# A change to a kernel

A Trainium2 kernel in raw Bass. Each change is traced through the code before it is run; then its result is given, and at the end why.

## The inputs

From the reference program:

~~~python
kernel_name = 'mk_seq_postln_d4_jaxref_r8_dfb3c9'
~~~

The reference program's inputs, by name, type and shape:

~~~text
L0_attn_x: float32 [8, 256, 128]
L0_attn_ln1_g: float32 [128]
L0_attn_ln1_b: float32 [128]
L0_attn_in_proj_w: float32 [256, 128]
L0_attn_conv_x_w: float32 [128, 1, 4]
L0_attn_conv_x_b: float32 [128]
L0_attn_conv_z_w: float32 [128, 1, 4]
L0_attn_conv_z_b: float32 [128]
L0_attn_x_proj_w: float32 [40, 128]
L0_attn_dt_proj_w: float32 [128, 8]
L0_attn_dt_proj_b: float32 [128]
L0_attn_A_log: float32 [128, 16]
L0_attn_Dp: float32 [128]
L0_attn_out_proj_w: float32 [128, 256]
L0_attn_ln2_g: float32 [128]
L0_attn_ln2_b: float32 [128]
L0_attn_mlp_w1: float32 [512, 128]
L0_attn_mlp_b1: float32 [512]
L0_attn_mlp_w2: float32 [128, 512]
L0_attn_mlp_b2: float32 [128]
L0_ffn_w_ln1: float32 [128]
L0_ffn_w_ln2: float32 [128]
L0_ffn_W_kvd: float32 [128, 32]
L0_ffn_W_qd: float32 [128, 32]
L0_ffn_W_ku: float32 [32, 64]
L0_ffn_W_qu: float32 [32, 64]
L0_ffn_W_vu: float32 [32, 128]
L0_ffn_W_ropeq: float32 [32, 64]
L0_ffn_W_ropek: float32 [128, 64]
L0_ffn_W_o: float32 [128, 128]
L0_ffn_Wg_s: float32 [128, 128]
L0_ffn_Wu_s: float32 [128, 128]
L0_ffn_Wd_s: float32 [128, 128]
L0_ffn_Wg_r: float32 [7, 128, 128]
L0_ffn_Wu_r: float32 [7, 128, 128]
L0_ffn_Wd_r: float32 [7, 128, 128]
L0_ffn_W_router: float32 [128, 7]
L0_ffn_routing_bias: float32 [7]
L1_attn_Wq: float32 [256, 128]
L1_attn_Wk: float32 [256, 128]
L1_attn_Wv: float32 [256, 128]
L1_attn_Wo: float32 [128, 256]
L1_ffn_w1: float32 [512, 128]
L1_ffn_b1: float32 [512]
L1_ffn_w2: float32 [128, 512]
L1_ffn_b2: float32 [128]
L2_attn_Wkqv: float32 [16, 128, 264]
L2_attn_bkqv: float32 [16, 264]
L2_attn_Wp: float32 [128, 128]
L2_attn_bp: float32 [128]
L2_ffn_router_w: float32 [8, 128]
L2_ffn_w1: float32 [8, 256, 128]
L2_ffn_b1: float32 [8, 256]
L2_ffn_w2: float32 [8, 128, 256]
L2_ffn_b2: float32 [8, 128]
L3_attn_W_attn: float32 [3072, 128]
L3_attn_b_attn: float32 [3072]
L3_attn_W_proj: float32 [128, 1024]
L3_attn_b_proj: float32 [128]
L3_ffn_gate_w: float32 [8, 128]
L3_ffn_wg: float32 [8, 128, 176]
L3_ffn_wu: float32 [8, 128, 176]
L3_ffn_wd: float32 [8, 176, 128]
L3_ffn_swg: float32 [128, 352]
L3_ffn_swu: float32 [128, 352]
L3_ffn_swd: float32 [352, 128]
~~~

## The kernel

This version passes the check below. Parts that the changes do not touch are left out, as marked.

~~~python
from contextlib import ExitStack
import numpy as np
import concourse.bass as bass
from concourse import mybir
F32 = mybir.dt.float32
BF16 = mybir.dt.bfloat16
ALU = mybir.AluOpType
ACT = mybir.ActivationFunctionType
AX = mybir.AxisListType
NB, T, D = 8, 256, 128
NC, NT = 4, 16
CH = 512
NEG = -1.0e30
OUTSIDE = -3.0e38
TAKEN = -3.3e38
BUDGET = 51 - 1
ROUNDS = (BUDGET + 7) // 8
WEIGHTS = [
# ... lines 19 to 27 left out
    [("wq", 1024), ("wk", 1024), ("wv", 1024), ("bq", 8), ("bk", 8), ("bv", 8), ("wp", 1024), ("bp", 128)],
    [("rt", 8), ("wg", 1792), ("wu", 1792), ("wd", 1792)],
]
WMAX = max(sum(n for _, n in w) for w in WEIGHTS) + 32
# ... lines 32 to 38 stand in the diff
LANES = 3
ROUTED = (1, 5, 7)
LANE = {0: 0, 1: 1, 2: 2, 3: 2}
PREP = -1
def places(entries):
    at, out = 0, {}
    for name, n in entries:
        out[name] = (at, n)
        at += n
# ... lines 48 to 78 stand in the diff
    "0.y": {"b": (1, 2, 1)}, "0.m": {"T": (3, 4, 1)}, "0.h": {"b": (0, 1, 1)},
    "0.o": {"b": (0, 1, 1)},
    "1.n": {"T": (0, 1, 1)}, "1.kq": {"b": (0, 1, 1), "c": (0, 1, 1)}, "1.v": {"b": (0, 1, 1)},
    "1.wo": {"b": (0, 1, 1)}, "1.m": {"T": (4, 5, 1)}, "1.rt": {"b": (0, 1, 1)}, "1.up": {"b": (0, 1, 1), "c": (0, 2, 1)},
# ... lines 83 to 100 left out
BEGIN = (2, 2)
THIRDS = {1: 5, 4: 5, 6: 4}
# ... lines 103 to 110 stand in the diff
for _b in range(2):
    HELD["2.o", 4 * _b] = [("O", 0, ("2.y", _b, 0), 4, 1), ("Q", 0, ("2.y", _b, 0), 4, 1)]
for _u in range(UNITS):
    HELD["1.sc", _u] = [(f"S{j}", 0, ("1.ex", 2 * _u + j // 2, 0), 1, 1) for j in range(4)]
# ... lines 115 to 130 left out
KINDS = sorted({k for e in EMITS.values() for k in e} | {"km_a", "km_v", "dA", "hc_v", "hc_g"})
def emits(name, n, g):
    if name == "0.hc":
        return {"hc_v" if g == "V" else "hc_g": (0, 1)}
# ... lines 135 to 145 stand in the diff
    return TILED.get((x.name, x.at), TILED.get(x.name, "F"))
def last_reader(i):
    return 4 * (i // 4) + 2 + i % 4 // 2
def stage_steps(s, c):
    out = []
    def add(name, n=0, *needs):
        out.append((name, n, needs))
# ... lines 153 to 183 left out
    if s == 0:
# ... lines 185 to 193 left out
        for q in range(16):
            by = "0.rb" if c == BEGIN[0] and q < BEGIN[1] else "0.rp"
            if by == "0.rb":
                if q == 0:
# ... lines 198 to 207 stand in the diff
            add("0.hc", q, ("0.st", q))
        for k in range(4):
# ... lines 210 to 327 left out
        self.i, self.free, self.full, self.done = i, free, full, done
# ... lines 329 to 331 left out
        self.parts, self.at = parts_of(name, n), 0
# ... lines 333 to 336 left out
        before = None
# ... lines 338 to 381 left out
    full, done, uses, close = [0] * 8, [0] * 8, {}, {}
    table, tiles = "e", "F"
# ... lines 384 to 416 left out
        more = 0.0
# ... lines 418 to 423 left out
        for role, last, fulls, gives in opened(x):
# ... lines 425 to 463 left out
    def wait_ge(self, sem, n):
        if n > self.seen.get(id(sem), 0):
            self.seen[id(sem)] = n
            self.e.wait_ge(sem, n)
# ... lines 468 to 473 left out
    def last(self):
        return self.sem, self.n
ROOM = 10912
def network(nc, x, ws, cf, cb, rep, rws, out):
    with ExitStack() as ctx:
# ... lines 479 to 482 left out
        order, uses = order_of_steps()
        counts = count_results(order)
        bank = [ctx.enter_context(nc.psum_tensor(f"bank{i}", [128, 512], F32)) for i in range(8)]
        full = [sem(f"full{i}") for i in range(8)]
        done = [sem(f"done{i}") for i in range(8)]
        has = {k: sem("has_" + k) for k in KINDS}
# ... lines 489 to 492 left out
        d_ew, d_er = [sem(f"d_ew{c}") for c in range(NC)], [sem(f"d_er{c}") for c in range(NC)]
# ... lines 494 to 497 left out
        W = [sb(f"W{i}", [128, (4520, WMAX + 1024)[i]], F32) for i in range(2)]
# ... lines 499 to 511 left out
        def cst(name, rows=128):
            a, n = cmap[name]
            return CF[0:rows, a:a + n]
# ... lines 515 to 517 left out
        def wt(s, name, lo=0, hi=128):
            a, n = wmaps[s][name]
            a += W_AT.get(s, 0)
            return W[W_IN[s]][lo:hi, a:a + n]
# ... lines 522 to 524 left out
        def st(c, at, n):
# ... lines 526 to 536 left out
        def ring0(c, q):
            return ar(c, 3640 + (q % STATES) * 512, 512)
# ... lines 539 to 545 stand in the diff
            i, lane = q % STATES, LANE[c]
            earlier = sum(LANE[k] == lane for k in range(c)) * len(range(i, 16, STATES))
            by_pe = lane == LANE[BEGIN[0]] and i < BEGIN[1]
            return d_rp[lane][i], 16 * (earlier + q // STATES + 1 - by_pe)
        def s1(c, k):
            return ar(c, k * 512, 512)
# ... lines 552 to 560 left out
        def tiles_of(s, c, g):
            px, k = pexp(s, c, g // 3), g % 3
            at = [j * 384 + 256 for j in range(4)] if k == 2 else [(2 * k + j) * 384 + i * 128 for j in range(2) for i in range(2)]
# ... lines 564 to 572 left out
        def yt(s, c):
            return s1(c, 8) if s == 1 else ar(c, 2080, 512)
        def hidden(s, c, n):
            k = n % HIDDEN[s]
            return ar(c, 6144 + k * 1024, 1024) if s == 5 else ar(c, (8736 if s == 1 else 8192) + k * 512, 512)
# ... lines 578 to 586 stand in the diff
        def spread(s, c):
            return d_er[c], 16 * {1: 1, 5: 2, 7: 6}[s]
# ... lines 589 to 598 left out
        def s3(c, k):
            return ar(c, k * 512, 512)
# ... lines 601 to 612 left out
        def head0(c, n):
            return ar(c, 5728 + n * 512, 512)
# ... lines 615 to 623 left out
        def u(role, name, c, n=0):
            return uses[role, name, c, n]
        def filled(x):
            return full[x.i], x.full
# ... lines 628 to 631 left out
        def after(kind, name, c, n=0, less=0):
            return has[kind], counts[kind, name, c, n] - less
# ... lines 634 to 653 left out
        def values(s, c, u, j, kt):
# ... lines 655 to 657 left out
            at = ((b * 2 + kt) * 4 + m) * 128 + 32 * j
            return vz(s, c)[:, at:at + 32]
        def values_in(s, c, t):
            v3 = vz(s, c)[:, t * 512:t * 512 + 544].rearrange("p (r x) -> p r x", x=136)[:, :, 0:128]
# ... lines 662 to 671 left out
        def _(e):
# ... lines 673 to 676 left out
            def load_w(s):
                n, at = ws[s].shape[1], W_AT.get(s, 0)
                e.dma_start(W[W_IN[s]][:, at:at + n], ws[s]).then_inc(d_w[s], 16)
# ... lines 680 to 694 left out
            for name, s, c, n, _ in order["D"]:
                if name == "0.wr":
                    on.wait_ge(*after("du", "0.du", c))
                    e.dma_start(rep[c], step0(c, 1)).then_inc(d_wr[c], 16)
                elif name == "0.rp":
                    g = group0(n)
                    on.wait_ge(d_wr[c], 16)
                    if n >= STATES:
                        y = uses["Y", "0.ac", c, 0]
                        on.wait_ge(full[y.i], y.full - 3 + (n - STATES) // 4)
                    e.dma_start(ring0(c, n), rep[c][8 * g:8 * g + 8, :].unsqueeze(0).to_broadcast([16, 8, 512])
# ... lines 706 to 716 stand in the diff
                                ).then_inc(d_er[c], 16)
                    if s == 7:
                        w2 = w.rearrange("(m i) t -> i m t", i=2)
                        for i in range(2):
                            e.dma_start(to[48 * i:48 * i + 48, 4096:6144].rearrange("p (m t) -> p m t", m=4),
                                        w2[i].unsqueeze(0).to_broadcast([48, 4, 512])).then_inc(d_er[c], 16)
                        ones = cf[0, cmap["one"][0]:cmap["one"][0] + 128]
                        e.dma_start(to[96:128, 4096:6144].rearrange("p (m t) -> p m t", m=16),
                                    ones.unsqueeze(0).unsqueeze(0).to_broadcast([32, 16, 128])).then_inc(d_er[c], 16)
# ... lines 726 to 733 left out
            e.wait_ge(d_out, 16 * NC)
        @block.tensor
        def _(e):
            on = Waits(e)
            def mm(o, lhsT, rhs, start=True, stop=True):
                return e.matmul(o, lhsT, rhs, start=start, stop=stop, skip_group_check=True)
# ... lines 740 to 758 left out
            for name, s, c, n, p in order["P"]:
# ... lines 760 to 783 left out
                elif name == "0.in":
                    b, ps = first(name, c, n)
                    on.wait_ge(*emptied(u("T", "0.n", c)))
                    on.wait_ge(*after("taps", "0.w", PREP))
# ... lines 788 to 800 left out
                elif name == "0.dt":
                    b, ps = first(name, c)
                    on.wait_ge(*emptied(u("b", "0.f", PREP)))
                    on.wait_ge(*emptied(u("b", "0.in", c, 0)))
                    mm(ps[:, :], wt(0, "dtw"), s0(c, 6)).then_inc(full[b.i], 1)
# ... lines 806 to 815 stand in the diff
                    b = uses["Y", "0.ac", c, 0]
# ... lines 817 to 824 left out
                elif name == "0.y":
                    b, ps = first(name, c)
                    on.wait_ge(*emptied(uses["Y", "0.ac", c, 0]))
                    on.wait_ge(*emptied(u("b", "0.in", c, 1)))
                    for j in range(4):
                        js = slice(j * 128, (j + 1) * 128)
# ... lines 831 to 837 left out
                elif name in ("0.o", "3.o"):
                    b, ps = first(name, c)
                    hid = [s0(c, 4 + k) if s == 0 else s3(c, k) for k in range(4)]
                    w2 = wt(0, "w2") if s == 0 else bw3[:, 512:1024]
# ... lines 842 to 860 left out
                elif name == "1.v":
# ... lines 862 to 865 left out
                    for j in range(4):
                        js = slice(j * 128, (j + 1) * 128)
                        ins = mm(ps[:, js], s1(c, 1)[:, js], wt(1, "wv"))
                    ins.then_inc(full[b.i], 1)
                elif name == "1.sc":
                    bb, m = unit_of(1, n)
                    t0 = bb * 256
# ... lines 873 to 885 left out
                elif name == "4.ex":
                    bb, m = unit_of(4, n // 2)
                    t0, k = bb * 256, cols_(4, c)
# ... lines 889 to 916 left out
                elif name in ("1.pv", "4.pv"):
                    bb, m = unit_of(s, n)
# ... lines 919 to 940 left out
                elif name == "1.wo":
                    b, ps = first(name, c)
                    on.wait_ge(*emptied(uses["Y", "1.pv", c, 0]))
                    for j in range(4):
                        js = slice(j * 128, (j + 1) * 128)
                        ins = mm(ps[:, js], yt(1, c)[:, js], wt(1, "wo"))
                    ins.then_inc(full[b.i], 1)
                elif name in ("1.rt", "5.r", "7.r"):
# ... lines 949 to 952 left out
                    for j in range(4):
                        ins = mm(ps[:, j * 8:j * 8 + 8], xt[:, j * 128:(j + 1) * 128], wt(s, "rt"))
                    ins.then_inc(full[b.i], 1)
                elif name in ("1.wt", "5.wt", "7.wt"):
# ... lines 957 to 964 stand in the diff
                    for (b, ps), w in ((first(name, c, n), "wg"), (second(name, c, n), "wu")):
                        mm(ps[:, :], wt(s, w)[:, n * 128:(n + 1) * 128], xt).then_inc(full[b.i], 1)
                elif name in ("1.dn", "5.dn", "7.dn"):
                    o, h = uses["out", name, c, 0], hidden(s, c, n)
                    on.wait_ge(*free(o))
                    if n < SHARED[s]:
                        on.wait_ge(*emptied(u("c", f"{s}.up", c, n)))
                    else:
                        on.wait_ge(*after("gw", f"{s}.gw", c, n))
                    for j in range(4):
                        for f in range(1 + (s == 5)):
                            k = n * 2 + f if s == 5 else n
                            ins = mm(bank[o.i][:, j * 128:(j + 1) * 128], h[:, f * 512 + j * 128:f * 512 + (j + 1) * 128],
                                     wt(s, "w2" if s == 5 else "wd")[:, k * 128:(k + 1) * 128], n + j + f == 0, n == BLOCKS[s] - 1)
                    ins.then_inc(full[o.i], 1)
                elif name == "5.bb":
                    o = uses["out", "5.dn", c, 0]
                    on.wait_ge(*emptied(u("T", "5.wt", c)))
                    for j in range(4):
                        js = slice(j * 128, (j + 1) * 128)
                        ins = mm(bank[o.i][:, js], turned(5, c)[:, js], wt(5, "b2", 0, 8), False, True)
                    ins.then_inc(full[o.i], 1)
                elif name == "2.t":
                    lhs = cols_(2, c)[:, n * 128:(n + 1) * 128]
                    b, ps = first(name, c, n)
# ... lines 990 to 997 left out
                elif name == "2.h":
                    bb, x, two = n // 2, n % 2, [u(k, name, c, n) for k in "SR"]
                    for b in two:
                        on.wait_ge(*free(b))
                    for j in range(2):
                        on.wait_ge(*emptied(u("T", "2.u", c, 2 * bb + j)))
                    t0 = bb * 256
# ... lines 1005 to 1010 left out
                elif name == "2.o":
                    bb, h = n // 4, n % 4
# ... lines 1013 to 1030 left out
                elif name == "2.z":
# ... lines 1032 to 1034 left out
                    for j in range(4):
                        for h in range(2):
                            t0 = (j * 2 + h) * 128
# ... lines 1038 to 1078 left out
                elif name == "4.r":
                    b, ps = first(name, c)
                    on.wait_ge(*emptied(u("b", "4.a", PREP)))
# ... lines 1082 to 1084 left out
                elif name == "4.qk":
                    b, ps = first(name, c, n)
                    h = n % 4 * 4 + n // 4
                    on.wait_ge(*emptied(u("b", "4.g", PREP, n % 4)))
                    mm(ps[:, :], wt(4, "wq")[:, h * 128:(h + 1) * 128], cols_(4, c)).then_inc(full[b.i], 1)
                elif name == "4.w":
                    b, ps = first(name, c)
                    on.wait_ge(*emptied(uses["Y", "4.pv", c, 0]))
                    for j in range(4):
                        js = slice(j * 128, (j + 1) * 128)
                        ins = mm(ps[:, js], yt(4, c)[:, js], wt(4, "wp"))
                    ins.then_inc(full[b.i], 1)
                elif name == "5.up":
                    for b, ps, f in ((*first(name, c, n), 0), (*second(name, c, n), 1)):
                        at = (n * 2 + f) * 128
                        mm(ps[:, :], wt(5, "w1")[:, at:at + 128], cols_(5, c)).then_inc(full[b.i], 1)
# ... lines 1101 to 1103 left out
                elif name == "6.s" and p == 0:
                    b = u("S", name, c, n)
                    on.wait_ge(*free(b))
# ... lines 1107 to 1114 stand in the diff
                    on.wait_ge(*emptied(u("S", name, c, n)))
                    S, ps = sc6(c, n, 0), bank[b2.i]
                    mm(ps[:, 0:128], cst("low"), S[:, 0:128])
                    mm(ps[:, 128:384], cst("low"), S[:, 128:384], True, False)
                    mm(ps[:, 128:256], cst("one")[:, 0:128], S[:, 0:128], False, True).then_inc(full[b2.i], 1)
                elif name == "6.qk":
                    bb, m = unit_of(6, n)
# ... lines 1122 to 1126 left out
                elif name == "6.v":
                    b, ps = first(name, c, n)
                    bb, m = unit_of(6, n)
# ... lines 1130 to 1134 left out
                elif name == "6.o":
                    o = uses["out", "6.o", c, 0]
                    bb, m = unit_of(6, n)
                    if n == 0:
                        on.wait_ge(*free(o))
                    on.wait_ge(*emptied(u("Y", "6.pv", c, n)))
# ... lines 1141 to 1148 left out
        def _(e):
# ... lines 1150 to 1159 left out
            def evict(b, o, a):
                on.wait_ge(*filled(b))
                act(o, a, ACT.Copy).then_inc(done[b.i], 1)
# ... lines 1163 to 1172 left out
            for name, s, c, n, p in order["A"]:
# ... lines 1174 to 1275 left out
                elif name in ("1.ex", "4.ex", "6.ex"):
# ... lines 1277 to 1288 left out
                    ins.then_inc(has["ex"], 1)
# ... lines 1290 to 1294 left out
                elif name in ("1.tr", "4.tr", "6.tr"):
                    b = u("T", name, c, n)
                    if n >= THIRDS[s]:
                        on.wait_ge(*summed(s, c, (n - THIRDS[s]) // 3))
# ... lines 1299 to 1309 stand in the diff
                        on.wait_ge(*shared_out(s, c, n - HIDDEN[s]))
                    on.wait_ge(*filled(b))
# ... lines 1312 to 1327 left out
                elif name == "2.z":
                    for h in range(2):
                        b = u("TR"[h], name, c)
                        on.wait_ge(*filled(uses["Q", "2.o", c, 4]))
# ... lines 1332 to 1335 left out
                elif name == "3.h":
                    b = u("b", name, c, n)
                    on.wait_ge(*filled(b))
                    act(s3(c, n), bank[b.i][:, :], ACT.Gelu, bias=wt(3, "b1")[:, n:n + 1]).then_inc(done[b.i], 1)
# ... lines 1340 to 1342 left out
                elif name == "4.qk":
                    b, h = u("b", name, c, n), n % 4 * 4 + n // 4
                    if n >= 5:
                        on.wait_ge(*filled(u("S1", "4.ex", c, last_reader(n - 5))))
                    on.wait_ge(*emptied(u("b", "4.a", PREP)))
                    on.wait_ge(*filled(b))
# ... lines 1349 to 1355 stand in the diff
                        b = u("bc"[f], name, c, n)
                        if n >= HIDDEN[5]:
# ... lines 1358 to 1361 left out
                elif name == "6.p" and n == 1:
                    b = u("b", name, c, n)
                    on.wait_ge(*filled(b))
                    act(head0(c, 1), bank[b.i][:, :], ACT.Identity, bias=wt(6, "bk")[:, 0:1]).then_inc(done[b.i], 1)
                elif name == "6.qk":
                    b, m = u("c", name, c, n), unit_of(6, n)[1]
                    if n >= 2:
                        on.wait_ge(*filled(u("S1", "6.ex", c, 2 * n - 3)))
# ... lines 1370 to 1381 left out
        def _(e):
            on, own = Waits(e), Own(v_own)
            def tt(o, a, b, op):
                return e.tensor_tensor(o, a, b, op)
            def ts(o, a, s1_, s2_, op0, op1=None):
                return e.tensor_scalar(o, a, s1_, s2_, op0, op1) if op1 is not None else e.tensor_scalar(o, a, s1_, None, op0)
            def stt(o, a, s, b, op0, op1):
                return e.scalar_tensor_tensor(out=o, in0=a, scalar=s, in1=b, op0=op0, op1=op1)
            def reduce(o, a, op, negate=False):
                return e.tensor_reduce(o, a, AX.X, op, negate=negate)
# ... lines 1392 to 1400 left out
            def layer_norm(c, src, negate=True):
# ... lines 1402 to 1407 left out
                ts(st(c, 32, 4).rearrange("p (j t) -> p j t", t=1), mv[:, :, 1:2], 1e-5, None, ALU.add).then_inc(has["ve"], 1)
            def rms_norm(c, src):
# ... lines 1410 to 1415 left out
                tt(st(c, 32, 4).rearrange("p (j t) -> p j t", t=1), q3, mv[:, :, 1:2], ALU.add).then_inc(has["ve"], 1)
            def rms_inverse(name, c):
# ... lines 1418 to 1420 left out
                e.reciprocal(st(c, 52, 4), st(c, 48, 4)).then_inc(has["inv"], 1)
            def layer_apply(name, c, s, src, o):
                on.wait_ge(*after("rstd", name, c, s))
                for j in range(4):
                    js = slice(j * 128, (j + 1) * 128)
                    ins = ts(o[:, js], src[:, js], st(c, 24 + 2 * j, 1), st(c, 40 + j, 1), ALU.subtract, ALU.mult)
                return ins
            def v3(a):
# ... lines 1429 to 1448 stand in the diff
            on.wait_ge(d_c, 16)
            begun = set()
            for name, s, c, n, p in order["V"]:
# ... lines 1452 to 1506 left out
                elif name == "0.dr":
                    ex, dd = s0(c, 13), s0(c, 15)
# ... lines 1509 to 1578 left out
                elif name in ("1.ex", "4.ex", "6.ex"):
                    unit, h = n // 2, n % 2
                    bb, m = unit_of(s, unit)
# ... lines 1582 to 1625 left out
                elif name == "1.wo":
# ... lines 1627 to 1629 left out
                    tt(s1(c, 3), bank[b.i][:, :], rows(1, c), ALU.add).then_inc(done[b.i], 1)
                elif name == "1.m" and p == 0:
                    on.wait_ge(*emptied(u("b", "1.wo", c)))
                    rms_norm(c, s1(c, 3))
                elif name == "1.m":
                    b = u("T", name, c)
                    on.wait_ge(*filled(b))
# ... lines 1637 to 1659 stand in the diff
                    on.wait_ge(*emptied(b))
                    on.wait_ge(*filled(b2))
                    tt(h, bank[b2.i][:, :], h, ALU.mult).then_inc(done[b2.i], 1)
                elif name in ("1.e", "5.e", "7.e"):
# ... lines 1664 to 1666 left out
                    tt(to, bank[o.i][:, :], res, ALU.add).then_inc(done[o.i], 1)
# ... lines 1668 to 1672 left out
                elif name == "2.r" and p == 0:
                    sq, sm = wk2(c, n)[:, 1024:1536], wk2(c, n)[:, 1536:1568]
                    on.wait_ge(*after("sq", name, c, n))
                    reduce(sm[:, 0:8], sq.rearrange("p (h d) -> p h d", d=64), ALU.add).then_inc(has["ss"], 1)
                elif name == "2.r":
                    sm = wk2(c, n)[:, 1536:1568]
# ... lines 1679 to 1682 left out
                    e.reciprocal(v2(c)[:, n * 4:(n + 1) * 4, 64:65], norms2(c, n)[:, 4:8].unsqueeze(2)).then_inc(has["sn"], 1)
# ... lines 1684 to 1737 left out
                elif name == "4.a" and p == 0:
                    tt(pre[:, 16:32], wt(4, "bq"), wt(4, "bk"), ALU.mult).then_inc(has["qb"], 1)
                elif name == "4.a":
                    b = u("b", name, c)
                    on.wait_ge(*filled(b))
                    ts(pre[:, 32:80], bank[b.i][:, 0:48], SCALE4, None, ALU.mult).then_inc(done[b.i], 1)
                elif name == "4.r":
                    b = u("b", name, c)
                    on.wait_ge(*emptied(u("b", "4.a", PREP)))
                    on.wait_ge(*filled(b))
                    tt(row4(c).rearrange("p (i h) -> p i h", i=4), bank[b.i][:, 0:64].rearrange("p (i h) -> p i h", i=4),
                       pre[:, 64:80].unsqueeze(1).to_broadcast([128, 4, 16]), ALU.add).then_inc(done[b.i], 1)
                elif name == "4.qk":
                    b, h = u("b", name, c, n), n % 4 * 4 + n // 4
                    if n >= 5:
                        on.wait_ge(*filled(u("S1", "4.ex", c, last_reader(n - 5))))
                    on.wait_ge(*emptied(u("b", "4.a", PREP)))
                    on.wait_ge(*filled(b))
                    ts(q4(c, n), bank[b.i][:, :], SCALE4, pre[:, 32 + h:33 + h], ALU.mult, ALU.add).then_inc(done[b.i], 1)
                elif name == "4.w":
                    b = u("b", name, c)
                    on.wait_ge(*filled(b))
                    on.wait_ge(*after("x4", "4.x", c))
# ... lines 1761 to 1814 stand in the diff
                    stt(sc6(c, n, 0), bank[b.i][:, 0:384], 0.0, cst("relum"), ALU.max, ALU.mult).then_inc(done[b.i], 1)
                elif name == "6.s":
                    b2 = u("C", name, c, n)
                    on.wait_ge(*filled(b2))
                    stt(sc6(c, n, 1), bank[b2.i][:, 0:384], -1.0, cst("outm"), ALU.mult, ALU.add).then_inc(done[b2.i], 1)
                elif name == "6.m":
                    r, bb = n // 2, n % 2
                    R, N, m8 = sc6(c, bb, 0), sc6(c, bb, 1), sc6(c, bb, 2, 16)
                    src, k = N if r == 0 else R, BUDGET - 8 * r
                    if r == 0:
                        on.wait_ge(*emptied(u("C", "6.s", c, bb)))
# ... lines 1826 to 1836 left out
                elif name == "6.b":
                    R, N = sc6(c, n, 0), sc6(c, n, 1)
# ... lines 1839 to 1841 left out
                    tt(R, R, N, ALU.add).then_inc(has["bias"], 1)
# ... lines 1843 to 1900 left out
                    e.tensor_tensor(h, h, w, ALU.mult).then_inc(has["gw"], 1)
# ... lines 1902 to 1960 left out
def wide(a, rows=128):
    out = np.zeros((128, a.shape[1]), np.float32)
    out[0:a.shape[0]] = a
    return out
# ... lines 1965 to 1968 left out
def row(a, k=1):
    return wide(np.tile(a.reshape(1, -1), (1, k)))
def lay_out(i):
    g = lambda p: (lambda n: np.asarray(i[p + n]))
    out = []
    L = g("L0_attn_")
# ... lines 1975 to 1982 left out
    L = g("L0_ffn_")
    def heads(a, at, rot=False):
# ... lines 1985 to 2001 left out
    out.append({"ln1": cols(L("w_ln1")), "ln2": cols(L("w_ln2")),
# ... lines 2003 to 2005 left out
                "rb": np.tile(np.append(L("routing_bias"), np.float32(0.0)).reshape(1, 8), (128, 4)),
                "wg": cat(L("Wg_r"), L("Wg_s")), "wu": cat(L("Wu_r"), L("Wu_s")), "wd": cat(L("Wd_r"), L("Wd_s"))})
    L = g("L1_attn_")
    out.append({"wqkv": np.concatenate([L("Wq").T, L("Wk").T, L("Wv").T], 1), "wo": fold(L("Wo").T, 2)})
    L = g("L1_ffn_")
    out.append({"w1": fold(L("w1"), 4), "w2": L("w2"), "b1": cols(L("b1")), "b2": row(L("b2"))})
    L = g("L2_attn_")
    W, B = L("Wkqv"), L("bkqv")
    flat_ = lambda a: a.transpose(1, 0, 2).reshape(128, -1)
    turn = lambda a: a.transpose(2, 0, 1).reshape(128, -1)
    out.append({"wk": turn(W[:, :, 0:128]), "wq": turn(W[:, :, 128:256]), "wv": flat_(W[:, :, 256:264]),
                "bk": B[:, 0:128].T, "bq": B[:, 128:256].T, "bv": cols(B[:, 256:264]), "wp": L("Wp"),
                "bp": row(L("bp"))})
    L = g("L2_ffn_")
    out.append({"rt": L("router_w").T, "w1": L("w1").transpose(2, 0, 1).reshape(128, -1), "b1": cols(L("b1")),
                "w2": L("w2").reshape(8, 128, 2, 128).transpose(3, 0, 2, 1).reshape(128, -1), "b2": wide(L("b2"))})
    L = g("L3_attn_")
    W, B = L("W_attn").T, L("b_attn")
    out.append({"wq": W[:, 0:1024], "wk": W[:, 1024:2048], "wv": W[:, 2048:3072], "bq": cols(B[0:1024]),
                "bk": cols(B[1024:2048]), "bv": cols(B[2048:3072]), "wp": fold(L("W_proj").T, 8),
                "bp": row(L("b_proj"))})
    L = g("L3_ffn_")
    def up(a, sh):
# ... lines 2029 to 2040 left out
        packed.append(np.ascontiguousarray(np.concatenate([d[n] for n, _ in entries], 1)))
    return packed
def constants():
# ... lines 2044 to 2056 left out
    relum = np.concatenate([(q < p) & (q != 0), (q != 0) & (p >= 0), q < p], 1).astype(np.float32)
    outm = np.concatenate([(q > p), np.zeros((128, 128), bool), q > p], 1).astype(np.float32) * np.float32(OUTSIDE)
    outm[outm == 0] = 0.0
    offd = np.concatenate([(q != p), np.ones((128, 128), bool), q != p], 1).astype(np.float32) * np.float32(NEG)
    d = {"ident": f(np.eye(128)), "cosk": cos, "sink": sin, "cosq": cos * sc, "sinq": sin * sc, "low": low,
         "stm": np.concatenate([tri, np.ones((128, 128), np.float32), tri], 1), "relum": relum,
# ... lines 2063 to 2069 stand in the diff
    cb = np.concatenate([b[n] for n, _ in CONSTB], 1).astype(np.float32)
    cb = (np.ascontiguousarray(cb).view(np.uint32) >> 16).astype(np.uint16)
    return cf, cb
def kernel(**inputs):
# ... lines 2074 to 2086 left out
    rws = nc.dram_tensor("rws", (len(ROUTED) * NC, 8, CH), F32).ap()
# ... lines 2088 to 2090 left out
~~~

## The check

Each version is built for the chip and then run in the instruction-level simulator with its race detector on. The run must end, and the outputs must be finite and agree with the reference within bounds. A version can fail by a data race, a semaphore race, a deadlock, NaN or inf, wrong values, a read of memory that it has not written, or a refusal by the build. The simulator fills memory that was never written with NaN and refuses most reads of bytes that still belong to an earlier tile.

## Change 1, to the kernel above

~~~diff
--- before.py
+++ after.py
@@ -32,7 +32,7 @@
 W_AT = {3: WMAX - 1160, 2: WMAX}
 W_IN = {0: 0, 4: 0, 6: 0, 1: 1, 2: 1, 3: 1, 5: 1, 7: 1}
 CONSTS = [("ident", 128), ("mhalf", 20), ("one", 128), ("rows8", 128), ("cosk", 256), ("sink", 256), ("cosq", 256), ("sinq", 256), ("low", 128),
-          ("stm", 384), ("relum", 384), ("outm", 384), ("offd", 384), ("hm", 4)]
+          ("stm", 384), ("relum", 384), ("outm", 384), ("offd", 384), ("hm", 4), ("half", 1)]
 FIRST = 148
 FIRST0 = 1816
 CONSTB = [("mask", 384)]
@@ -48,31 +48,31 @@
     return out, at
 PARTS = {
     "0.a": "V.16 A.10 V.08", "0.n": "V1.43 G1.02 V1.12 P.46 A.70", "0.rb": "P.87", "0.in": "P3.43 A.67", "0.w": "V1.16",
-    "0.bc": "P1.73 A1.12", "0.wr": "D1.3", "0.rp": "D1.5", "0.da": ("P.89 A.74", "A.70", "A.70", "A.70"),
+    "0.bc": "P1.73 A1.12", "0.wr": "D1.3", "0.rp": "D1.5", "0.da": ("P.87 A.74", "A.70"),
     "0.dt": "P.87 A2.35 V.43", "0.ln": "A.63", "0.dr": "V2.25", "0.du": "V1.40", "0.f": "P.25 A.28", "0.st": "V1.33", "0.hc": "V.72|G1.30", "0.db": "G1.27", "0.ac": "P.88",
     "0.y": "V.68 P1.80 V.62", "0.m": "V1.68 G1.25 A1.62 P.45 A.74", "0.h": "P.87 A.65", "0.o": "P3.59 V.70",
     "0.e": "V1.72 G1.65 V.85 A1.61", "1.r": "A1.61", "1.n": "P.45 A.63", "1.vz": "G1.83", "1.kq": "P1.73 V1.31 G1.20", "1.v": "P.91 A.72",
     "1.km": ("A1.28", "V.96"), "1.sc": "P.67", "1.ex": "V1.13 A1.77", "1.nm": "V.13 G1.61", "1.tr": "P.45 A.55|V.64",
     "1.pv": "P.67", "1.y": "A.57|V.66", "1.wo": "P.91 V.66", "1.m": "V1.60 G1.05 V.35 A1.24 P.45 V1.32",
-    "1.rt": "P.82 V.17 A.20 V3.30", "1.up": "P1.73 A.56 V.64", "1.wt": "P.42 A.56", "1.gw": "G1.30", "1.e": "V.64",
+    "1.rt": "P.82 V.17 A.20 V3.30", "1.up": "P1.73 A.56 V.64", "1.wt": "P.13 A.24", "1.gw": "G1.30", "1.e": "V.64",
     "1.dn": "P.90", "2.t": "P1.31 A1.52 V.71", "2.u": "P.45 A.55", "2.r": "G1.08 V.68 G1.64 V.62 G.62",
     "2.h": "P.67 V1.06", "2.o": "P.68", "2.y": "V1.50", "2.z": "P.88 A1.0 P1.80 V.67", "3.p": "V4.40 G2.60 P.46 A.55",
     "3.h": "P.87 A.64", "3.o": "P3.58 V.69", "4.vz": "G1.77", "4.a": "V.09 P12.35 V.21", "0.b": "P.27 A.28",
     "3.b": "P.27 A.28", "4.b": "P.5 A.25", "6.b2": "P2.05 A.26", "1.a": "P1.0 V.25 A.62", "0.x": "G2.60", "3.x": "G1.28",
     "4.x": "G1.28", "6.x": "G1.27", "4.g": "P.90 A.55", "4.r": "P.81 V.20", "load": "D14.0", "4.v": "P.90 V.85",
     "4.qk": "P.87 A.66|V.70", "4.ex": "P1.31 V1.14 G.45 A1.77", "4.nm": "V.13 G1.61", "4.tr": "P.45 A.55|V.64", "4.pv": "P.67",
-    "4.y": "A.57|V.66", "4.w": "P.91 V.69", "5.r": "P.82 V1.40 A.22 V2.45", "5.wt": "P.42 A.55", "5.bb": "P.9",
+    "4.y": "A.57|V.66", "4.w": "P.91 V.69", "5.r": "P.82 V1.40 A.22 V2.45", "5.wt": "P.45 A.55", "5.bb": "P.9",
     "5.gw": "G2.36", "5.e": "V.67", "5.up": "P1.73 A1.27", "5.dn": "P1.80", "6.p": ("P.87 V.74", "P.87 A.66"),
     "6.s": "P.66 V.55 P.88 V.54", "6.a": "V.07", "6.m": "V1.33", "6.b": "V1.49", "6.qk": "P1.73 V.66 A.81",
     "6.v": "P.87 A.57|V.66", "6.ex": "P.66 V1.16 A1.77", "6.nm": "V.13 G1.61", "6.tr": "P.45 A.55|V.64",
     "6.pv": "P1.31 A.56|V.66", "6.o": "P.90", "6.e": "V.69", "7.r": "P.82 V.83 A.21 V4.00", "7.up": "P1.73 A.58 V.66",
-    "7.wt": "P.42 A.59", "7.gw": "G1.28", "7.dn": "P.90", "7.e": "V.64", "ew": "D2.0", "er": "D9.0",
+    "7.wt": "P.13 A.24", "7.gw": "G1.28", "7.dn": "P.90", "7.e": "V.64", "ew": "D2.0", "er": "D9.0",
     "f": "V1.70 G1.29 A1.61 P.45 A.57|V.66", "g": "V1.42 G1.02 V1.07",
 }
 TABLE = {"0.a": "e", "0.in": "s", "0.dt": "e", "0.ln": "n", "0.da": "e", "0.h": "g", "1.ex": "e", "1.rt": "e", "1.up": "s", "2.t": "e", "3.h": "g",
          "4.ex": "e", "5.r": "e", "5.up": "g", "6.ex": "e", "7.r": "e", "7.up": "s"}
 TILED = {"0.da": "r", "0.rb": "r", "1.sc": "r", "5.bb": "r", "0.f": "r", "0.b": "r", "3.b": "r", "1.a": "r", "0.ac": "c", "1.pv": "c", "4.pv": "c",
-         "1.wt": "c", "5.wt": "c", "7.wt": "c", "2.h": "q", "6.ex": "q", ("6.s", 0): "q", "6.pv": "d"}
+         "2.h": "q", "6.ex": "q", "6.pv": "d"}
 HOP = {"P": 0.25, "A": 0.15, "V": 0.15, "G": 0.15, "D": 2.0}
 OPENS = {
     "0.n": {"T": (3, 4, 1)}, "0.in": {"b": (0, 1, 1)}, "0.bc": {"b": (0, 1, 1), "c": (0, 1, 1)}, "0.dt": {"b": (0, 1, 1)}, "0.f": {"b": (0, 1, 1)},
@@ -103,8 +103,9 @@
 HELD = {("0.ac", 0): [("Y", 0, ("0.y", 0, 0), 4, 1)], ("1.pv", 0): [("Y", 0, ("1.y", 0, 0), 8, 1)],
         ("4.pv", 0): [("Y", 0, ("4.y", 0, 0), 8, 1)], ("6.o", 0): [("out", 0, ("6.e", 0, 0), 8, 1)]}
 BLOCKS, SHARED, HIDDEN = {1: 8, 5: 8, 7: 14}, {1: 1, 5: 0, 7: 2}, {1: 4, 5: 4, 7: 5}
-for _q in range(0, 16, 4):
-    HELD["0.da", _q] = [("ABCD"[_k], 0, ("0.st", _q + _k, 0), 1, 1) for _k in range(4)]
+for _q in range(16):
+    if _q % 2 == 0:
+        HELD["0.da", _q] = [("A", 0, ("0.st", _q, 0), 1, 1), ("B", 0, ("0.st", _q + 1, 0), 1, 1)]
 HELD["0.rb", 0] = [("bc"[_q], 0, ("0.st", _q, 0), 1, 1) for _q in range(BEGIN[1])]
 for _s in BLOCKS:
     HELD[f"{_s}.dn", 0] = [("out", 0, (f"{_s}.e", 0, 0), BLOCKS[_s] + (_s == 5), 1)]
@@ -135,11 +136,11 @@
     if name == "1.km":
         return {"km_v": (0, 1)} if n else {"km_a": (0, 1)}
     if name == "0.da":
-        return {"dA": (n % 4 == 0, 1)}
+        return {"dA": (1 - n % 2, 1)}
     return EMITS.get(name, {})
 def parts_of(name, n):
     t = PARTS[name]
-    t = t[n % len(t)] if isinstance(t, tuple) else t
+    t = t[n % 2] if isinstance(t, tuple) else t
     both = [x.split("|") for x in t.split()]
     return [("".join(y[0] for y in x), float(x[0][1:]), float(x[-1][1:])) for x in both]
 def tiled(x):
@@ -198,10 +199,10 @@
                     add(by, 0, ("0.du", 0))
             else:
                 add(by, q, ("0.wr", 0), *([("0.ac", (q - STATES) // 4)] if q >= STATES else []))
-            if q % 4:
+            if q % 2:
                 add("0.da", q, ("0.da", q - 1))
             else:
-                add("0.da", q, ("0.du", 0), ("0.a", 0, PREP), *([("0.st", q - 3)] if q >= 4 else []))
+                add("0.da", q, ("0.du", 0), ("0.a", 0, PREP), *([("0.st", q - 2)] if q >= 2 else []))
             if by == "0.rp":
                 add("0.db", q, (by, q), ("0.bc", 0))
             add("0.st", q, ("0.da", q), ("0.db", q) if by == "0.rp" else (by, 0), ("0.bc", 0), *([("0.st", q - 1)] if q else []))
@@ -539,7 +540,7 @@
         def group0(q):
             return q % 4 * 4 + q // 4
         def decays0(c, q):
-            return uses["ABCD"[q % 4], "0.da", c, q - q % 4]
+            return uses["AB"[q % 2], "0.da", c, q - q % 2]
         def by_pe(c, q):
             return c == BEGIN[0] and q < BEGIN[1]
         def repeated(c, q):
@@ -578,9 +579,11 @@
         def shares_at(s, c):
             return ar(c, 4608 if s == 1 else 2048, (BLOCKS[s] - SHARED[s]) * 512)
         def turned(s, c):
-            return (s1(c, 0) if s == 1 else s3(c, 2))[0:8, :]
+            return s3(c, 2)[0:8, :] if s == 5 else (s1(c, 0) if s == 1 else s3(c, 2))[:, 0:128]
+        def slot(s, c, k):
+            return router(s, c).rearrange("p (j x) -> p j x", x=32)[:, :, 8 * k:8 * k + 8]
         def router(s, c):
-            return (s1(c, 7) if s == 1 else s3(c, 0))[:, 32:64]
+            return (s1(c, 7) if s == 1 else s3(c, 0))[:, 0:128]
         def shared_out(s, c, n):
             o = uses["out", f"{s}.dn", c, 0]
             return full[o.i], o.full - (BLOCKS[s] - 1 + (s == 5)) + n
@@ -706,11 +709,16 @@
                                 ).then_inc(repeated(c, n)[0], 16)
                 elif name == "ew":
                     on.wait_ge(*emptied(u("T", f"{s}.wt", c)))
-                    e.dma_start(rws[ROUTED.index(s) * NC + c], turned(s, c)).then_inc(d_ew[c], 16)
+                    w = rws[ROUTED.index(s) * NC + c]
+                    if s == 5:
+                        e.dma_start(w, turned(s, c)).then_inc(d_ew[c], 16)
+                    else:
+                        for j in range(4):
+                            e.dma_start(w[:, j * 128:(j + 1) * 128], turned(s, c)[32 * j:32 * j + 8, :]).then_inc(d_ew[c], 16)
                 elif name == "er":
                     E = 7 if s == 1 else 8
                     w, to = rws[ROUTED.index(s) * NC + c], shares_at(s, c)
-                    on.wait_ge(d_ew[c], 16 * (ROUTED.index(s) + 1))
+                    on.wait_ge(d_ew[c], 16 * {1: 4, 5: 5, 7: 9}[s])
                     if s == 1:
                         on.wait_ge(*filled(u("b", "1.rt", c)))
                     e.dma_start(to[:, 0:E * 512], w[0:E, :].rearrange("e t -> (e t)").unsqueeze(0).to_broadcast([128, E * 512])
@@ -806,10 +814,10 @@
                 elif name in ("0.rb", "0.da"):
                     on.wait_ge(d_late, 16)
                     on.wait_ge(*after("du", "0.du", c))
-                    some = [uses[k, name, c, n] for k in ("ABCD" if name == "0.da" else "bc")]
-                    for b in some:
+                    two = [uses["AB"[k] if name == "0.da" else "bc"[k], name, c, n] for k in range(2)]
+                    for b in two:
                         on.wait_ge(*free(b))
-                    for k, b in enumerate(some):
+                    for k, b in enumerate(two):
                         r, w = slice(32 * (n % 4 + k), 32 * (n % 4 + k) + 32), n // 4 * 128
                         mm(bank[b.i][:, :], wt(0, "sel")[r, w:w + 128], step0(c, 0 if name == "0.da" else 1)[r, :]).then_inc(full[b.i], 1)
                 elif name == "0.ac":
@@ -957,8 +965,9 @@
                     b = u("T", name, c)
                     on.wait_ge(*free(b))
                     on.wait_ge(*after("rt_w", "1.rt" if s == 1 else f"{s}.r", c))
-                    for j in range(4):
-                        ins = e.transpose(bank[b.i][0:8, j * 128:(j + 1) * 128], router(s, c)[:, j * 8:(j + 1) * 8], cst("ident"))
+                    w = s3(c, 0) if s == 5 else router(s, c)
+                    for j in range(4 if s == 5 else 1):
+                        ins = e.transpose(bank[b.i][:, j * 128:(j + 1) * 128], w[:, 32 * j:32 * j + 128], cst("ident"))
                     ins.then_inc(full[b.i], 1)
                 elif name in ("1.up", "7.up"):
                     xt = s1(c, 5) if s == 1 else cols_(s, c)
@@ -1107,8 +1116,8 @@
                     on.wait_ge(*emptied(u("b", "6.p", c, 0)))
                     on.wait_ge(*emptied(u("b", "6.p", c, 1)))
                     q0, k0, t0, ps = head0(c, 0), head0(c, 1), n * 256, bank[b.i]
-                    mm(ps[:, 0:128], q0[0:64, t0:t0 + 128], k0[0:64, t0:t0 + 128])
-                    mm(ps[:, 128:384], q0[0:64, t0 + 128:t0 + 256], k0[0:64, t0:t0 + 256]).then_inc(full[b.i], 1)
+                    mm(ps[:, 0:128], q0[:, t0:t0 + 128], k0[:, t0:t0 + 128])
+                    mm(ps[:, 128:384], q0[:, t0 + 128:t0 + 256], k0[:, t0:t0 + 256]).then_inc(full[b.i], 1)
                 elif name == "6.s":
                     b2 = u("C", name, c, n)
                     on.wait_ge(*free(b2))
@@ -1299,11 +1308,11 @@
                     evict(b, third(s, c, n), bank[b.i][:, :])
                 elif name == "1.rt":
                     on.wait_ge(*emptied(u("b", name, c)))
-                    lg = s1(c, 7)[:, 0:32]
+                    lg = slot(1, c, 2)
                     act(lg, lg, ACT.Exp, scale=-1.0).then_inc(has["rt_a"], 1)
                 elif name in ("1.wt", "5.wt", "7.wt"):
                     b = u("T", name, c)
-                    evict(b, turned(s, c), bank[b.i][0:8, :])
+                    evict(b, turned(s, c), bank[b.i][0:8, :] if s == 5 else bank[b.i][:, 0:128])
                 elif name in ("1.up", "7.up"):
                     b = u("b", name, c, n)
                     if n >= HIDDEN[s]:
@@ -1349,7 +1358,7 @@
                     act(q4(c, n), bank[b.i][:, :], ACT.Identity, bias=pre[:, 32 + h:33 + h], scale=SCALE4).then_inc(done[b.i], 1)
                 elif name in ("5.r", "7.r"):
                     on.wait_ge(*after("rt_v", name, c))
-                    at = s3(c, 0)[:, 32:72] if name == "5.r" else s3(c, 0)[:, 0:32]
+                    at = router(5, c).rearrange("p (j x) -> p j x", x=32)[:, :, 0:16] if name == "5.r" else slot(7, c, 1)
                     act(at, at, ACT.Exp).then_inc(has["rt_a"], 1)
                 elif name == "5.up":
                     for f in range(2):
@@ -1429,20 +1438,19 @@
                 return a.rearrange("p (j e) -> p j e", j=4)
             def largest(vals, m8):
                 for j in range(4):
-                    own(e.max(m8[:, j * 8:j * 8 + 8], vals[:, j * 8:j * 8 + 8]))
+                    own(e.max(m8[:, j, :], vals[:, j, :]))
                 on.wait_ge(*own.last())
             def take_two(o, vals, m8):
-                own(e.memset(v3(m8)[:, :, 2:8], TAKEN))
+                own(e.memset(m8[:, :, 2:8], TAKEN))
                 on.wait_ge(*own.last())
                 for j in range(4):
-                    js = slice(j * 8, j * 8 + 8)
-                    own(e.match_replace(o[:, js], m8[:, js], vals[:, js], TAKEN))
+                    own(e.match_replace(o[:, j, :], m8[:, j, :], vals[:, j, :], TAKEN))
             def scaled(vals, sums, parts):
                 own(reduce(sums[:, 0:4], parts, ALU.add))
                 on.wait_ge(*own.last())
                 own(e.reciprocal(sums[:, 4:8], sums[:, 0:4]))
                 on.wait_ge(*own.last())
-                own(tt(v3(vals), v3(vals), sums[:, 4:8].unsqueeze(2).to_broadcast([128, 4, 8]), ALU.mult))
+                own(tt(vals, vals, sums[:, 4:8].unsqueeze(2).to_broadcast([128, 4, 8]), ALU.mult))
             def kept(o, marked, vals):
                 on.wait_ge(*own.last())
                 return stt(o, marked, TAKEN, vals, ALU.is_equal, ALU.mult)
@@ -1637,23 +1645,22 @@
                     ts(s1(c, 5), bank[b.i][:, :], wt(1, "ln2"), None, ALU.mult).then_inc(done[b.i], 1)
                     own(tt(s1(c, 6), s1(c, 3), rows(1, c), ALU.add))
                 elif name == "1.rt" and p == 0:
-                    b, lg = u("b", name, c), s1(c, 7)[:, 0:32]
-                    on.wait_ge(*filled(b))
-                    tt(lg, bank[b.i][:, 0:32], wt(1, "rb"), ALU.add).then_inc(done[b.i], 1)
+                    b = u("b", name, c)
+                    on.wait_ge(*filled(b))
+                    tt(slot(1, c, 2), v3(bank[b.i][:, 0:32]), v3(wt(1, "rb")), ALU.add).then_inc(done[b.i], 1)
                 elif name == "1.rt":
-                    sm = s1(c, 7)
-                    lg, wt_, pr, m8, mk = (sm[:, k:k + 32] for k in (0, 32, 64, 96, 128))
+                    wt_, pr, lg, m8 = (slot(1, c, k) for k in range(4))
                     on.wait_ge(*after("rt_a", name, c))
                     own(ts(lg, lg, 1.0, None, ALU.add))
                     on.wait_ge(*own.last())
                     own(e.reciprocal(pr, lg))
                     on.wait_ge(*own.last())
-                    own(e.memset(v3(pr)[:, :, 7:8], -1.0))
+                    own(e.memset(pr[:, :, 7:8], -1.0))
                     on.wait_ge(*own.last())
                     largest(pr, m8)
-                    take_two(mk, pr, m8)
-                    scaled(pr, sm[:, 160:168], v3(m8)[:, :, 0:2])
-                    kept(wt_, mk, pr).then_inc(has["rt_w"], 1)
+                    take_two(lg, pr, m8)
+                    scaled(pr, s1(c, 7)[:, 128:136], m8[:, :, 0:2])
+                    kept(wt_, lg, pr).then_inc(has["rt_w"], 1)
                 elif name in ("1.up", "7.up"):
                     b, b2 = u("b", name, c, n), u("c", name, c, n)
                     h = hidden(s, c, n)
@@ -1761,54 +1768,52 @@
                     tt(ar(c, 2720, 512), bank[b.i][:, :], rows(4, c), ALU.add).then_inc(done[b.i], 1)
                     on.wait_ge(*emptied(b))
                 elif name == "5.r" and p == 0:
-                    b, sm = u("b", name, c), s3(c, 0)
-                    lg, wt_ = sm[:, 0:32], sm[:, 32:64]
-                    on.wait_ge(*filled(b))
-                    e.tensor_copy(lg, bank[b.i][:, 0:32]).then_inc(done[b.i], 1)
+                    b = u("b", name, c)
+                    wt_, e8, lg, m8 = (slot(5, c, k) for k in range(4))
+                    on.wait_ge(*filled(b))
+                    e.tensor_copy(lg, v3(bank[b.i][:, 0:32])).then_inc(done[b.i], 1)
                     on.wait_ge(*emptied(b))
                     on.wait_ge(*own.last())
-                    m8 = sm[:, 96:128]
                     largest(lg, m8)
-                    top = v3(m8)[:, :, 0:1]
-                    own(tt(v3(wt_), v3(lg), top.to_broadcast([128, 4, 8]), ALU.subtract))
-                    tt(sm[:, 64:72].rearrange("p (j e) -> p j e", j=4), v3(m8)[:, :, 0:2], top.to_broadcast([128, 4, 2]), ALU.subtract
-                       ).then_inc(has["rt_v"], 1)
+                    top = m8[:, :, 0:1].to_broadcast([128, 4, 8])
+                    own(tt(wt_, lg, top, ALU.subtract))
+                    tt(e8, m8, top, ALU.subtract).then_inc(has["rt_v"], 1)
                 elif name == "5.r":
-                    sm = s3(c, 0)
-                    lg, wt_, m8, mk = sm[:, 0:32], sm[:, 32:64], sm[:, 96:128], sm[:, 128:160]
-                    take_two(mk, lg, m8)
+                    wt_, e8, lg, m8 = (slot(5, c, k) for k in range(4))
+                    on.wait_ge(*after("rt_v", name, c))
+                    take_two(lg, lg, m8)
                     on.wait_ge(*after("rt_a", name, c))
-                    scaled(wt_, sm[:, 160:168], sm[:, 64:72].rearrange("p (j e) -> p j e", j=4))
-                    kept(wt_, mk, wt_).then_inc(has["rt_w"], 1)
+                    scaled(wt_, s3(c, 0)[:, 128:136], e8[:, :, 0:2])
+                    kept(wt_, lg, wt_).then_inc(has["rt_w"], 1)
                 elif name == "7.r" and p == 0:
-                    b, sm = u("b", name, c), s3(c, 0)
-                    lg, wt_ = sm[:, 0:32], sm[:, 32:64]
-                    on.wait_ge(*filled(b))
-                    e.tensor_copy(lg, bank[b.i][:, 0:32]).then_inc(done[b.i], 1)
+                    b, top = u("b", name, c), s3(c, 0)[:, 128:132]
+                    wt_, pr, lg, m8 = (slot(7, c, k) for k in range(4))
+                    on.wait_ge(*filled(b))
+                    e.tensor_copy(lg, v3(bank[b.i][:, 0:32])).then_inc(done[b.i], 1)
                     on.wait_ge(*emptied(b))
                     on.wait_ge(*own.last())
-                    own(reduce(sm[:, 128:132], v3(lg), ALU.max))
-                    on.wait_ge(*own.last())
-                    tt(v3(lg), v3(lg), sm[:, 128:132].unsqueeze(2).to_broadcast([128, 4, 8]), ALU.subtract).then_inc(has["rt_v"], 1)
+                    own(reduce(top, lg, ALU.max))
+                    on.wait_ge(*own.last())
+                    tt(pr, lg, top.unsqueeze(2).to_broadcast([128, 4, 8]), ALU.subtract).then_inc(has["rt_v"], 1)
                 elif name == "7.r":
-                    sm = s3(c, 0)
-                    lg, wt_, m8, mk = sm[:, 0:32], sm[:, 32:64], sm[:, 96:128], sm[:, 128:160]
+                    sm = s3(c, 0)[:, 136:152]
+                    wt_, pr, lg, m8 = (slot(7, c, k) for k in range(4))
                     on.wait_ge(*after("rt_a", name, c))
-                    scaled(lg, sm[:, 160:168], v3(lg))
-                    on.wait_ge(*own.last())
-                    largest(lg, m8)
-                    own(reduce(sm[:, 168:172], v3(m8)[:, :, 0:2], ALU.add))
-                    take_two(mk, lg, m8)
-                    own(ts(sm[:, 168:172], sm[:, 168:172], 1e-20, None, ALU.add))
-                    on.wait_ge(*own.last())
-                    own(e.reciprocal(sm[:, 172:176], sm[:, 168:172]))
-                    on.wait_ge(*own.last())
-                    own(tt(v3(lg), v3(lg), sm[:, 172:176].unsqueeze(2).to_broadcast([128, 4, 8]), ALU.mult))
-                    kept(wt_, mk, lg).then_inc(has["rt_w"], 1)
+                    scaled(pr, sm[:, 0:8], pr)
+                    on.wait_ge(*own.last())
+                    largest(pr, m8)
+                    own(reduce(sm[:, 8:12], m8[:, :, 0:2], ALU.add))
+                    take_two(lg, pr, m8)
+                    own(ts(sm[:, 8:12], sm[:, 8:12], 1e-20, None, ALU.add))
+                    on.wait_ge(*own.last())
+                    own(e.reciprocal(sm[:, 12:16], sm[:, 8:12]))
+                    on.wait_ge(*own.last())
+                    own(tt(pr, pr, sm[:, 12:16].unsqueeze(2).to_broadcast([128, 4, 8]), ALU.mult))
+                    kept(wt_, lg, pr).then_inc(has["rt_w"], 1)
                 elif name == "6.p" and n == 0:
                     b = u("b", name, c, n)
                     on.wait_ge(*filled(b))
-                    ts(head0(c, 0), bank[b.i][:, :], wt(6, "bq")[:, 0:1], 0.125, ALU.add, ALU.mult).then_inc(done[b.i], 1)
+                    ts(head0(c, 0), bank[b.i][:, :], wt(6, "bq")[:, 0:1], cst("half"), ALU.add, ALU.mult).then_inc(done[b.i], 1)
                 elif name == "6.s" and p == 0:
                     b = u("S", name, c, n)
                     on.wait_ge(*filled(b))
@@ -2063,7 +2068,7 @@
          "outm": outm, "offd": offd,
          "mhalf": f(np.array([[-0.5] * 8 + [0.5] * 8 + [-1.0] * 4])), "one": np.ones((128, 128), np.float32),
          "rows8": np.concatenate([(q[:, 0:32] == 8 * k + p % 8) for k in range(4)], 1).astype(np.float32),
-         "hm": (p // 8 % 4 == np.arange(4)[None, :]).astype(np.float32)}
+         "hm": (p // 8 % 4 == np.arange(4)[None, :]).astype(np.float32), "half": (p < 64) * np.float32(0.125)}
     cf = np.concatenate([d[n] for n, _ in CONSTS], 1).astype(np.float32)
     m = np.where(q > p, NEG, 0.0)
     b = {"mask": np.concatenate([m, 0 * m, m], 1)}
~~~

### Trace

1. Hunks in order.
- `CONSTS` gains ("half", 1); the constants get `"half": (p < 64) * 0.125`.
- `PARTS`: costs; "0.da" becomes a 2-tuple; `parts_of` indexes `t[n % 2]`.
- `TILED` loses "1.wt", "5.wt", "7.wt" and ("6.s", 0).
- `HELD["0.da", q]`: pairs of banks A, B at even q instead of four banks; `emits` "dA", the "0.da" needs and `decays0` follow.
- `turned` is [128, 128] for s = 1, 7; new `slot`; `router` is columns 0:128.
- "ew": four DMAs for s = 1, 7; "er" waits `d_ew` at 16 × {4, 5, 9}.
- PE "0.rb"/"0.da": two matmuls; "*.wt" transposes; "6.s" contracts 128 rows.
- ScalarE "1.rt", evict, "5.r"/"7.r"; VectorE router steps on slots; "6.p" scales by `cst("half")`.

2. "0.da" in pairs. For n = 0, k = 0, 1, rows are 0:32 and 32:64; for n = 2, rows 64:96 and 96:128; for n = 14, `w` = 384 and rows 64:128. State q therefore still reads row group q % 4 and column block q // 4. Do two row tiles write one bank? The Trainium skill, "PSUM — Partial Sum Buffer", forbids that for concurrent row tiles; A and B are two banks, and a bank's next use is behind `free(b)`. The PE part exists only at even n, by "P.87 A.74" and "A.70"; `emits` gives part 1 for even n and part 0 for odd n, matching them. `decays0(c, 5)` gives `uses["B", "0.da", c, 4]`, released by ("0.st", 5). The need moves from 0.st(q−3) to 0.st(q−2); at q = 2 that is 0.st(0), already added. The ScalarE "0.da" code and the reuse of its output are left out.

3. `d_ew` counts. Stage 1 adds 4 × 16 = 64, stage 5 adds 16 (80), stage 7 adds 64 (144). The waits are 64, 80, 144: each is the full total, so no partial count passes, and the sync queue issues the next "ew" only after that "er" wait or later.

4. Slot layout. For token group j, slot k is columns 32j + 8k to 32j + 8k + 8. For s = 1, 7 one transpose of `router` [128, 128] puts slot 0 (`wt_`) of group j on partitions 32j to 32j + 8, which the DMA `turned(s, c)[32 * j:32 * j + 8, :]` takes to `w[:, j*128:(j+1)*128]`. The mapping equals the old one. Are all 128 columns written first? Stage 1: lg slot 2 by `tt`, pr slot 1 by `reciprocal`, m8 slot 3 by `largest`, `wt_` slot 0 by `kept`. Stage 7: lg, pr, m8, `wt_` likewise. All 128 columns are written, and `rt_w` fires on `kept`, behind `own.last()`.

5. Values in those columns. After `take_two`, m8 and lg hold TAKEN = −3.3e38, finite in fp32 (limit about 3.4e38). A transpose moves it without sums. In stage 1, `scaled` reads `m8[:, :, 0:2]`, untouched by the memset of 2:8. pr column 7 is −1 times a reciprocal: finite.

6. Stage 5 transposes. `w[:, 32*j:32*j+128]` of `s3(c, 0)` covers columns 0:128, 32:160, 64:192, 96:224. Router steps write 0:128 and sums at 128:136; columns 136:224 have no router writer. Who wrote them? `s3(c, k)` is `ar(c, k*512, 512)`, and ScalarE "3.h" writes `act(s3(c, n), ...)` over all 512 columns, with n = 0 among the four blocks that "3.o" reads as `hid`. The bytes are written and finite or later overwritten. They land on PSUM partitions 8 and up, and the evict copies only `[0:8, :]`. Could another engine write columns 176:224 at that time? The old code used up to column 168 in stage 5; `shares_at` starts at 2048, `hidden` at 6144, `turned` at 1024. The place of `cols_(5, c)` and the stage 4 buffers are left out; earlier writers on VectorE are behind the "4.w" chain, and no printed line writes there during "5.wt".

7. Stage 5 arithmetic. `wt_` = lg − top, `e8` = m8 − top over all 8 columns. ScalarE takes Exp over columns 0:16 of each group, slots 0 and 1, after `rt_v`. The `own(tt(wt_...))` carries no wait before `rt_v`, as the increment sits on the next VectorE instruction; the old lines had the same pair, and the queue is strict FIFO per "PSUM — Partial Sum Buffer". New hazard: `e8` now reads m8[2:8], which `take_two` memsets. The added `on.wait_ge(*after("rt_v", name, c))` closes it. ScalarE touches slots 0 and 1 while `take_two` touches 2 and 3: disjoint elements, though the strided ranges interleave. `match_replace(lg, m8, lg)` is exactly in place per j, with fp32 [128, 8] operands; the Trainium skill does not say anything against it. `scaled` waits `rt_a`, sums `e8[:, :, 0:2]`, as before. `kept` waits on own, then compares lg with TAKEN.

8. Stage 7 and stage 1 ordering. Stage 7: `tt(pr, lg, top)` follows waits on the reduce; Exp on slot 1 after `rt_v`; part two waits `rt_a`. `take_two(lg, pr, m8)` overwrites lg, last read by the `tt` that raised `rt_v`, which `rt_a` follows. The memset of m8[2:8] does not overlap the reduce of m8[0:2]. `sm` = 136:152 does not overlap `top` at 128:132. Stage 1: lg is overwritten after `reciprocal`, waited by `own.last()`. The first write of slot 2 moves from columns 0:32 to within 0:128 of `s1(c, 7)`, a region the old step also used.

9. Evict and `turned`. For s = 1, 7 the evict writes 128 partitions × 128 columns of `s1(c, 0)` or `s3(c, 2)` instead of 8 × 512. Any earlier reader of that block across all partitions also covered partitions 0:8, which the old evict overwrote. The PSUM read `[:, 0:128]` is fully written by the transpose.

10. "6.s" with 128 rows. `head0(c, 0)` is written whole by `ts` with (x + bq) × half: 0.125 on partitions 0:64, 0 on 64:128. `head0(c, 1)` is written whole by ScalarE. Rows 64:128 add 0 × finite = 0, so scores are unchanged. Both pointer scalars are fp32 [128, 1] from partition 0, as "DVE: scalar operands, raw-bit mode, write accounting and state across instructions" requires one dtype. Does another step read `head0(c, 0)[64:128]`? "6.qk" lines are left out; no printed line does. Is "half" loaded? It sits at the end of `CF`, beyond FIRST = 148, so it arrives with the late load; stage 6 follows PE steps that wait `d_late`, if that semaphore covers it; the load lines are left out. `(p < 64)` has shape [128, 1], as "hm" broadcasts `p` against a row; the concatenation holds. `CF` grows by 4 bytes a partition.

11. Schedule. Changed costs and `TILED` reorder steps and reassign banks; waits come from `uses` and `counts`, computed from the order. Fewer held banks ease pressure.

12. Weighing. No fault is certain in the printed lines. The riskiest new access is the stage 5 transpose of columns 136:224 of `s3(c, 0)`, closed for unwritten memory by `act(s3(c, n), bank[b.i][:, :], ACT.Gelu, ...)` in "3.h"; next is the m8 memset, closed by the added `rt_v` wait. A race uncovered by the new order remains possible. The forecast is a pass.

Verdict before the run: it passes the check (chance of passing: 72 in 100).

### Result

The version passed the check.

## Why change 1 passed

A near version failed with a data race:

~~~text
PsumBankConflict: PSUM bank conflict (core 0): PE WRITE(bank1) and the earlier PE WRITE(bank1) both use PSUM bank 1, partitions 0-31, and nothing orders them: the earlier instruction is PE instruction #3022 and engine PE is only synchronized with PE instructions through #3005. PSUM collision: two Tensor Engine matmuls from different row tiles (stationary operands at SBUF partitions 0 and 32, tiling mode 32x128) write the same PSUM bank quadrant (partitions 0-127 and 0-127) without ordering. The PE array runs different row tiles of one tiling mode concurrently; on trn2 this is NRT error 1004 (PSUM_COLLISION) at 4 or more fp32 columns per matmul and silently wrong sums at 1-2 columns.
[cut]
~~~

From that version to this one (the hunks that bear on the fault; 2 others are left out):

~~~diff
--- before.py
+++ after.py
@@ -580,5 +580,5 @@
             return ar(c, 4608 if s == 1 else 2048, (BLOCKS[s] - SHARED[s]) * 512)
         def turned(s, c):
-            return (s1(c, 0) if s == 1 else s3(c, 2))[:, 0:128]
+            return s3(c, 2)[0:8, :] if s == 5 else (s1(c, 0) if s == 1 else s3(c, 2))[:, 0:128]
         def slot(s, c, k):
             return router(s, c).rearrange("p (j x) -> p j x", x=32)[:, :, 8 * k:8 * k + 8]
@@ -963,5 +966,8 @@
                     on.wait_ge(*free(b))
                     on.wait_ge(*after("rt_w", "1.rt" if s == 1 else f"{s}.r", c))
-                    e.transpose(bank[b.i][:, 0:128], router(s, c), cst("ident")).then_inc(full[b.i], 1)
+                    w = s3(c, 0) if s == 5 else router(s, c)
+                    for j in range(4 if s == 5 else 1):
+                        ins = e.transpose(bank[b.i][:, j * 128:(j + 1) * 128], w[:, 32 * j:32 * j + 128], cst("ident"))
+                    ins.then_inc(full[b.i], 1)
                 elif name in ("1.up", "7.up"):
                     xt = s1(c, 5) if s == 1 else cols_(s, c)
@@ -986,6 +992,5 @@
                     for j in range(4):
                         js = slice(j * 128, (j + 1) * 128)
-                        r = slice(32 * j, 32 * j + 8)
-                        ins = mm(bank[o.i][:, js], turned(5, c)[r, :], wt(5, "b2", 32 * j, 32 * j + 8), False, True)
+                        ins = mm(bank[o.i][:, js], turned(5, c)[:, js], wt(5, "b2", 0, 8), False, True)
                     ins.then_inc(full[o.i], 1)
                 elif name == "2.t":
@@ -1308,5 +1313,5 @@
                 elif name in ("1.wt", "5.wt", "7.wt"):
                     b = u("T", name, c)
-                    evict(b, turned(s, c), bank[b.i][:, 0:128])
+                    evict(b, turned(s, c), bank[b.i][0:8, :] if s == 5 else bank[b.i][:, 0:128])
                 elif name in ("1.up", "7.up"):
                     b = u("b", name, c, n)
@@ -2019,5 +2024,5 @@
     L = g("L2_ffn_")
     out.append({"rt": L("router_w").T, "w1": L("w1").transpose(2, 0, 1).reshape(128, -1), "b1": cols(L("b1")),
-                "w2": L("w2").reshape(8, 128, 2, 128).transpose(3, 0, 2, 1).reshape(128, -1), "b2": np.tile(wide(L("b2"))[0:32], (4, 1))})
+                "w2": L("w2").reshape(8, 128, 2, 128).transpose(3, 0, 2, 1).reshape(128, -1), "b2": wide(L("b2"))})
     L = g("L3_attn_")
     W, B = L("W_attn").T, L("b_attn")
~~~

The place most open to breaking is stage 5, the one stage where a TensorE step also reads `turned`: "5.bb" runs four matmuls into `bank[o.i]`. The rule comes from the message and from the Trainium skill, "PSUM — Partial Sum Buffer", and they agree: matmuls from different row tiles of one tiling mode run concurrently and must not write one bank quadrant unordered.

The near version gave stage 5 the single-transpose layout, with group j on partitions 32j to 32j + 8. Its "5.bb" read `turned(5, c)[r, :]` with `r = slice(32 * j, 32 * j + 8)`, so the stationary operands start at partitions 0, 32, 64 and 96, all writing one bank with no wait between them. The message names operands at partitions 0 and 32, tiling mode 32x128, bank 1: likely j = 0 and j = 1 (PE instructions #3022 and a later one).

This version keeps `s3(c, 2)[0:8, :] if s == 5` in `turned`. Four transposes of `w[:, 32 * j:32 * j + 128]` put each group's slot 0 on partitions 0:8, columns j × 128. "5.bb" then reads `turned(5, c)[:, js]` and `wt(5, "b2", 0, 8)`: one row tile, in queue order. The row tiles of "0.da" stay safe through separate banks A and B. Chip behaviour: not run.

The trace in hindsight. Steps 3 (counts 64, 80, 144), 4 and 6 (columns 136:224 written by "3.h") carried the forecast. The trace applied the row-tile rule only to "0.da" in step 2 and never examined "5.bb", the reader of `turned(5, c)` that explains the `s == 5` branch; step 12 ranked another access as riskiest. Steps 2, 6 and 10 rested on left-out lines (ScalarE "0.da", the place of `cols_(5, c)`, "6.qk", the load of "half"), and step 7 on silence about in-place `match_replace`. The pass settles these, and the reordering doubt of step 12, for the simulator only.

To carry over. When a buffer's layout moves groups onto partitions 0, 32, 64 and 96, list every matmul that takes it as a stationary operand with few rows, and check that those from different row tiles of one tiling mode write different PSUM banks or bank quadrants, or are ordered by a wait or an explicit drain.
